# A change to a kernel

A Trainium2 kernel in Tile for eight cores. Each change is traced through the code before it is run; then its result is given, and at the end why.

## The inputs

From the reference program:

~~~python
kernel_name = 'mk_sandwich_d1_jaxref_r8_185eba'
~~~

The reference program's inputs, by name, type and shape, before any split over the cores:

~~~text
L0_attn_x: bfloat16 [8, 512, 128]
L0_attn_ln1_w: bfloat16 [128]
L0_attn_Wq: bfloat16 [128, 128]
L0_attn_Wk: bfloat16 [128, 128]
L0_attn_Wv: bfloat16 [128, 128]
L0_attn_rel_bias: bfloat16 [32, 16]
L0_attn_scale: bfloat16 [16]
L0_attn_Wo: bfloat16 [128, 128]
L0_attn_ln2_w: bfloat16 [128]
L0_attn_W1: bfloat16 [128, 512]
L0_attn_W2: bfloat16 [512, 128]
L0_ffn_router_w: bfloat16 [8, 128]
L0_ffn_gate_w: bfloat16 [8, 352, 128]
L0_ffn_up_w: bfloat16 [8, 352, 128]
L0_ffn_down_w: bfloat16 [8, 128, 352]
~~~

## The kernel

This version passes the check below. Lines that stand in the diff are not repeated here, as marked.

~~~python
# ... lines 1 to 6 stand in the diff
    get_dma_mask_from_physical,
    logical_to_physical_core_id,
)
BF = mybir.dt.bfloat16
F32 = mybir.dt.float32
AF = mybir.ActivationFunctionType
ALU = mybir.AluOpType
AX = mybir.AxisListType
ET = mybir.EngineType
CORES = ("core_a", "core_b", "hbm")
NSYNC = mybir.DependencyInfo(mybir.DependencyClass.NoSync, mybir.DependencyReason.DATA)
def input_shard_spec():
    return {
        "L0_attn_x": (CORES, None, None),
        "L0_ffn_gate_w": (CORES, None, None),
        "L0_ffn_up_w": (CORES, None, None),
        "L0_ffn_down_w": (CORES, None, None),
    }
def _bucket(d):
# ... lines 26 to 33 stand in the diff
    a[p, C_ID + p] = 1.0
    a[:, C_BLK:C_BLK + 128] = (p[:, None] // 8 == p[None, :] // 8)
# ... lines 36 to 231 stand in the diff
            if hf == 0:
                rounds = [(384, [(0, 0, 256, 0), (1, 128, 128, 256)])]
# ... lines 234 to 247 stand in the diff
                        pt = pp.tile([128, 2, 512], BF, name="pt", tag="pt")
                        sp = ps_s.tile([128, 2, 512], F32, name="ss", tag="s")
                        for (kb, qo, n, col) in parts:
                            for jj in range(2):
                                j = jp * 2 + jj
                                nc.tensor.matmul(out=sp[:, jj, col:col + n], lhsT=ktm[32 * j:32 * j + 32, c, kb * 128:(kb + 1) * 128],
                                                 rhs=qn[32 * j:32 * j + 32, q0 + qo:q0 + qo + n], start=True, stop=True, tile_position=(32 * j, 0))
                        last_exp[:] = [nc.scalar.activation(out=pt[:, :, :w], in_=sp[:, :, :w], func=AF.Exp)]
                        ei = c * 4 + jp * 2
                        if w == 384:
                            nc.vector.tensor_tensor(out=pt[:, :, 0:384], in0=pt[:, :, 0:384], in1=ee[:, ei:ei + 2, :], op=ALU.mult)
                        else:
# ... lines 260 to 342 stand in the diff
            nc.vector.tensor_copy(out=lg[:], in_=l_ps[:])
            mx = wk.tile([128, 2, 8], F32, name="mx")
            for t in range(2):
                nc.vector.max(out=mx[:, t, :], in_=lg[:, t, :])
            dl = wk.tile([128, 2, 8], F32, name="dl")
            nc.vector.tensor_tensor(out=dl[:], in0=lg[:], in1=mx[:, :, 0:1].broadcast_to([128, 2, 8]), op=ALU.subtract)
            ex = wk.tile([128, 2, 8], F32, name="ex")
            if hf == 0:
                last_exp[:] = [nc.scalar.activation(out=ex[:], in_=dl[:], func=AF.Exp)]
            else:
                th = wk.tile([128, 2, 8], F32, name="th")
                dep(nc.scalar.activation(out=th[:], in_=dl[:], func=AF.Tanh, scale=0.5), last_exp[0])
                dn = wk.tile([128, 2, 8], F32, name="dn")
                nc.vector.tensor_scalar(out=dn[:], in0=th[:], scalar1=-1.0, scalar2=1.0, op0=ALU.mult, op1=ALU.add)
                nc.vector.reciprocal(out=dn[:], in_=dn[:])
                nc.vector.scalar_tensor_tensor(out=ex[:], in0=th[:], scalar=1.0, in1=dn[:], op0=ALU.add, op1=ALU.mult)
            sm = wk.tile([128, 2], F32, name="sm")
            nc.vector.tensor_reduce(out=sm[:], in_=ex[:], axis=AX.X, op=ALU.add)
            rsm = wk.tile([128, 2], F32, name="rsm")
            nc.vector.reciprocal(out=rsm[:], in_=sm[:])
            mk = wk.tile([128, 2, 8], F32, name="mk")
            nc.vector.tensor_tensor(out=mk[:], in0=lg[:], in1=mx[:, :, 1:2].broadcast_to([128, 2, 8]), op=ALU.is_ge)
# ... lines 365 to 383 stand in the diff
            for e in range(8):
                for c in range(3):
                    n = 128 if c < 2 else 96
# ... lines 387 to 397 stand in the diff
                        if first is None:
# ... lines 399 to 439 stand in the diff
~~~

## The check

Each version is built for the chip and then run in the instruction-level simulator with its race detector on. The run must end, and the outputs must be finite and agree with the reference within bounds. A version can fail by a data race, a semaphore race, a deadlock, NaN or inf, wrong values, a read of memory that it has not written, or a refusal by the build. The simulator fills memory that was never written with NaN and refuses most reads of bytes that still belong to an earlier tile. Tile gives a tile its slot at its first write; tiles of one tag take their slots in the order in which the code first writes them, while other ready work may be reordered; a deadlock over slots is found when the kernel is built.

## Change 1, to the kernel above

~~~diff
--- before.py
+++ after.py
@@ -1,6 +1,7 @@
 import math
+from contextlib import ExitStack
+import ml_dtypes
 import numpy as np
-import ml_dtypes
 from concourse import bass, mybir
 from concourse.libnrt import (
     PhysicalAddress,
@@ -26,8 +27,8 @@
     if d < 16:
         return d
     return min(16 + int(np.float32(np.log(np.float32(d) / np.float32(16))) / np.float32(math.log(8.0)) * np.float32(16)), 31)
-C_ID, C_BLK, C_FLIP, C_SEL0, C_MASK = 0, 128, 256, 384, 512
-C_END = 516
+C_ID, C_BLK, C_SEL0, C_MASK = 0, 128, 256, 384
+C_END = 388
 def _consts():
     a = np.zeros((128, C_END), np.float32)
     p = np.arange(128)
@@ -36,196 +37,208 @@
     for c in range(4):
         a[:, C_MASK + c] = (p // 8) % 4 == c
     a[:, C_SEL0] = 1.0
-    a[p, C_FLIP + 127 - p] = 1.0
-    b = np.zeros((32, 384 + 1024), np.float32)
-    for i in range(128, 384):
-        d = i - 127
-        k = _bucket(d)
-        b[k, i] += 1.0
-        b[31, i] -= 1.0
+    b = np.zeros((64, 256), np.float32)
+    for i in range(256):
+        k = _bucket(i + 1)
+        for o in (0, 32):
+            b[o + k, i] += 1.0
+            b[o + 31, i] -= 1.0
+    s = np.zeros((8, 1024), np.float32)
     for e in range(8):
-        b[e, 384 + 128 * e: 384 + 128 * e + 128] = 1.0
-    return a.astype(ml_dtypes.bfloat16), b.astype(ml_dtypes.bfloat16)
+        s[e, 128 * e:128 * (e + 1)] = 1.0
+    return [v.astype(ml_dtypes.bfloat16) for v in (a, b, s)]
 def kernel(tc, ins, outs):
     nc = tc.nc
     x = ins["L0_attn_x"]
     out = outs[0]
-    ca, cb = _consts()
+    ca, cb, cs = _consts()
     ca_d = nc.inline_tensor(ca, name="ca_d")
     cb_d = nc.inline_tensor(cb, name="cb_d")
+    cs_d = nc.inline_tensor(cs, name="cs_d")
+    def raw(i):
+        return i.ins if hasattr(i, "ins") else i
     def dep(frm, to):
-        tc.add_manual_dep(frm.ins if hasattr(frm, "ins") else frm, (to.ins if hasattr(to, "ins") else to).name, NSYNC, reason="order")
-    from contextlib import ExitStack
+        tc.add_manual_dep(raw(frm), raw(to).name, NSYNC, reason="order")
     es = ExitStack()
     with es:
         cp = es.enter_context(tc.sbuf_pool(name="cp", bufs=1))
         wk = es.enter_context(tc.sbuf_pool(name="wk", bufs=2))
         pp = es.enter_context(tc.sbuf_pool(name="pp", bufs=8))
         dr = es.enter_context(tc.tile_pool(name="dr", bufs=1, space=bass.MemoryType.DRAM))
-        ps_y = es.enter_context(tc.psum_pool(name="ps_y", bufs=1))
-        ps_m = es.enter_context(tc.psum_pool(name="ps_m", bufs=2))
-        ps_o = es.enter_context(tc.psum_pool(name="ps_o", bufs=1))
         es2 = ExitStack()
-        ps_s = es2.enter_context(tc.psum_pool(name="ps_s", bufs=2))
+        ps_y = es2.enter_context(tc.psum_pool(name="ps_y", bufs=1))
+        ps_m = es2.enter_context(tc.psum_pool(name="ps_m", bufs=1))
+        ps_s = es2.enter_context(tc.psum_pool(name="ps_s", bufs=3))
+        misc = [ps_m]
+        def mtile(shape, dt=F32):
+            return misc[0].tile(shape, dt, name="mm", tag="m")
         mine = cp.tile([128, 1088], BF, name="mine")
         every = cp.tile([128, 8, 1088], BF, name="every")
-        gbuf = cp.tile([128, 8, 4, 128], BF, name="gbuf")
-        tcc = es.enter_context(tc.collective(replica_groups=[list(range(8))], shared_outs=[every[:], gbuf[:]], sems=2))
+        gb = [cp.tile([128, 8, 256], BF, name=f"gb{h}") for h in range(2)]
+        tcc = es.enter_context(tc.collective(replica_groups=[list(range(8))], shared_outs=[every[:], gb[0][:], gb[1][:]], sems=3))
         nc.scalar.preload_act_table_set("natural_log_exp_and_others")
         xs = cp.tile([128, 4, 128], BF, name="xs")
-        nc.sync.dma_start(out=xs[:], in_=x[0, :, :].rearrange("(t p) d -> p t d", p=128))
-        relb = cp.tile([32, 16], BF, name="relb")
-        nc.scalar.dma_start(out=relb[:], in_=ins["L0_attn_rel_bias"][:, :])
-        sc32 = cp.tile([32, 16], BF, name="sc32")
-        nc.scalar.dma_start(out=sc32[:], in_=ins["L0_attn_scale"][:].partition_broadcast(32))
-        cs2 = cp.tile([32, 1408], BF, name="cs2")
-        nc.scalar.dma_start(out=cs2[:, 0:384], in_=cb_d[:, 0:384])
+        nc.sync.dma_start(out=xs[:].rearrange("p (h t) d -> p h (t d)", h=2), in_=x[0, :, :].rearrange("(h p t) d -> p h (t d)", h=2, t=2))
+        rel2 = cp.tile([64, 16], BF, name="rel2")
+        nc.scalar.dma_start(out=rel2[0:32, :], in_=ins["L0_attn_rel_bias"][:, :])
+        nc.scalar.dma_start(out=rel2[32:64, :], in_=ins["L0_attn_rel_bias"][:, :])
+        sc64 = cp.tile([64, 16], BF, name="sc64")
+        nc.scalar.dma_start(out=sc64[:], in_=ins["L0_attn_scale"][:].partition_broadcast(64))
+        oh = cp.tile([64, 256], BF, name="oh")
+        nc.sync.dma_start(out=oh[:], in_=cb_d[:, :])
         cst = cp.tile([128, C_END], BF, name="cst")
         nc.sync.dma_start(out=cst[:], in_=ca_d[:, :])
         wqkv = cp.tile([128, 3, 128], BF, name="wqkv")
-        for i, n in enumerate(("Wq", "Wk", "Wv")):
-            nc.sync.dma_start(out=wqkv[:, i, :], in_=ins["L0_attn_" + n][:, :])
+        nc.gpsimd.dma_start(out=wqkv[:, 0, :], in_=ins["L0_attn_Wq"][:, :])
+        nc.gpsimd.dma_start(out=wqkv[:, 1, :], in_=ins["L0_attn_Wk"][:, :])
         ln1 = cp.tile([128, 1], BF, name="ln1")
         nc.sync.dma_start(out=ln1[:], in_=ins["L0_attn_ln1_w"][:].unsqueeze(1))
         sch = cp.tile([128, 1], BF, name="sch")
         nc.sync.dma_start(out=sch[:], in_=ins["L0_attn_scale"][:].unsqueeze(1).broadcast_to([16, 8]))
+        nc.gpsimd.dma_start(out=wqkv[:, 2, :], in_=ins["L0_attn_Wv"][:, :])
+        ga = cp.tile([128, 3, 128], BF, name="ga")
+        ua = cp.tile([128, 3, 128], BF, name="ua")
+        da = cp.tile([128, 352], BF, name="da")
+        wo = cp.tile([128, 128], BF, name="wo")
+        w1 = cp.tile([128, 512], BF, name="w1")
+        w2 = cp.tile([128, 4, 128], BF, name="w2")
         ln2 = cp.tile([128, 1], BF, name="ln2")
-        nc.gpsimd.dma_start(out=ln2[:], in_=ins["L0_attn_ln2_w"][:].unsqueeze(1))
-        wo = cp.tile([128, 128], BF, name="wo")
-        nc.gpsimd.dma_start(out=wo[:], in_=ins["L0_attn_Wo"][:, :])
-        w1 = cp.tile([128, 512], BF, name="w1")
-        nc.gpsimd.dma_start(out=w1[:], in_=ins["L0_attn_W1"][:, :])
-        w2 = cp.tile([128, 4, 128], BF, name="w2")
-        nc.gpsimd.dma_start(out=w2[:], in_=ins["L0_attn_W2"][:, :].rearrange("(c p) d -> p c d", p=128))
         rw = cp.tile([8, 128], BF, name="rw")
-        nc.gpsimd.dma_start(out=rw[:], in_=ins["L0_ffn_router_w"][:, :])
-        nc.gpsimd.dma_start(out=cs2[0:8, 384:1408], in_=cb_d[0:8, 384:1408])
+        selw = cp.tile([8, 1024], BF, name="selw")
+        fm = cp.tile([128, 8], F32, name="fm")
+        eps6 = cp.tile([128, 1], F32, name="eps6")
+        nc.vector.memset(eps6[:], 1e-6)
+        halfm = cp.tile([128, 2], F32, name="halfm")
+        nc.vector.memset(halfm[:], -0.5)
+        vx = cp.tile([128, 4, 16, 9], BF, name="vx")
+        nc.vector.memset(vx[:], 1.0)
+        fsb = cp.tile([16, 384], BF, name="fsb")
+        nc.vector.memset(fsb[:, 0:128], 0.0)
         ident = cst[:, C_ID:C_ID + 128]
         blk1 = cst[:, C_BLK:C_BLK + 128]
-        fm = cp.tile([128, 8], F32, name="fm")
-        nc.vector.tensor_copy(out=fm[:, 0:4], in_=cst[:, C_MASK:C_MASK + 4])
-        nc.vector.tensor_copy(out=fm[:, 4:5], in_=ln1[:])
-        nc.vector.tensor_copy(out=fm[:, 5:6], in_=ln2[:])
-        nc.vector.tensor_copy(out=fm[:, 6:7], in_=sch[:])
-        identf = cp.tile([128, 128], F32, name="identf")
-        nc.gpsimd.tensor_copy(out=identf[:], in_=ident)
-        eps6 = cp.tile([128, 1], F32, name="eps6")
-        nc.vector.memset(eps6[:], 1e-6)
-        halfm = cp.tile([128, 4], F32, name="halfm")
-        nc.vector.memset(halfm[:], -0.5)
-        st = wk.tile([128, 4, 6], F32, name="st")
-        mv = cp.tile([128, 4, 2], F32, name="mv")
-        for t in range(4):
-            nc.vector.bn_stats(out=st[:, t, :], in_=xs[:, t, :])
-        for t in range(4):
-            nc.vector.bn_aggr(out=mv[:, t, :], in_=st[:, t, :])
-        vv = wk.tile([128, 2, 4], F32, name="vv")
-        nc.vector.tensor_scalar(out=vv[:, 0, :], in0=mv[:, :, 1], scalar1=1.0 + 1e-6, scalar2=1e-11, op0=ALU.mult, op1=ALU.add)
-        nc.vector.tensor_scalar(out=vv[:, 1, :], in0=mv[:, :, 1], scalar1=1e-5, scalar2=None, op0=ALU.add)
-        rab = cp.tile([128, 2, 4], F32, name="rab")
-        nc.scalar.activation(out=vv[:], in_=vv[:], func=AF.Ln)
-        nc.scalar.activation(out=rab[:], in_=vv[:], func=AF.Exp, scale=-0.5)
-        xn = cp.tile([128, 4, 128], BF, name="xn")
-        xl = cp.tile([128, 4, 128], F32, name="xl")
-        xlb = cp.tile([128, 4, 128], BF, name="xlb")
-        for t in range(4):
-            nc.vector.tensor_scalar(out=xn[:, t, :], in0=xs[:, t, :], scalar1=mv[:, t, 0:1], scalar2=rab[:, 0, t:t + 1], op0=ALU.subtract, op1=ALU.mult)
-        xnp = ps_m.tile([128, 512], BF, name="mm", tag="m")
-        for t in range(4):
-            nc.tensor.transpose(out=xnp[:, t * 128:(t + 1) * 128], in_=xn[:, t, :], identity=ident)
-        xnT = cp.tile([128, 512], BF, name="xnT")
-        nc.vector.tensor_copy(out=xnT[:], in_=xnp[:])
-        xrp = ps_m.tile([128, 512], F32, name="mm", tag="m")
-        for t in range(4):
-            nc.tensor.matmul(out=xrp[:, t * 128:(t + 1) * 128], lhsT=xn[:, t, :], rhs=cst[:, C_FLIP:C_FLIP + 128], start=True, stop=True)
-        xnTr = cp.tile([128, 512], BF, name="xnTr")
-        nc.scalar.activation(out=xnTr[:], in_=xrp[:], func=AF.Copy)
-        wf = cp.tile([128, 3, 128], BF, name="wf")
-        nc.vector.tensor_scalar(out=wf[:], in0=wqkv[:], scalar1=fm[:, 4:5], scalar2=None, op0=ALU.mult)
-        rbs = cp.tile([32, 16], F32, name="rbs")
-        nc.vector.tensor_tensor(out=rbs[:].rearrange("b (c j) -> b c j", c=4), in0=relb[:].rearrange("b (j c) -> b c j", c=4), in1=sc32[:].rearrange("b (j c) -> b c j", c=4), op=ALU.mult)
-        ohf = cp.tile([32, 384], F32, name="ohf")
-        nc.gpsimd.tensor_copy(out=ohf[:], in_=cs2[:, 0:384])
-        fps = ps_m.tile([16, 384], F32, name="mm", tag="m")
-        nc.tensor.matmul(out=fps[:], lhsT=rbs[:], rhs=ohf[:], start=True, stop=True)
-        fsb = cp.tile([16, 384], BF, name="fsb")
-        nc.scalar.activation(out=fsb[:], in_=fps[:], func=AF.Exp)
-        nc.vector.memset(fsb[:, 0:128], 0.0)
+        rbs = cp.tile([64, 16], F32, name="rbs")
+        rbh = cp.tile([64, 16], BF, name="rbh")
+        perm = lambda a: a.rearrange("b (j c) -> b c j", c=4)
+        nc.vector.tensor_tensor(out=rbs[:].rearrange("b (c j) -> b c j", c=4), in0=perm(rel2[:]), in1=perm(sc64[:]), op=ALU.mult)
+        nc.vector.tensor_copy(out=rbh[:], in_=rbs[:])
+        nc.vector.tensor_tensor(out=rbh[32:64, :], in0=rbs[32:64, :], in1=rbh[32:64, :], op=ALU.subtract)
+        fps = mtile([16, 256])
+        nc.tensor.matmul(out=fps[:], lhsT=rbh[:], rhs=oh[:], start=True, stop=True)
+        nc.scalar.activation(out=fsb[:, 128:384], in_=fps[:], func=AF.Exp)
         fdr = dr.tile([16, 384], BF, name="fdr")
         nc.sync.dma_start(out=fdr[:], in_=fsb[:])
         ee = cp.tile([128, 16, 384], BF, name="ee")
         fap = fdr[:]
-        eload = []
         for c in range(4):
             src = bass.AP(fap.tensor, fap.offset + c * 4 * 384, [[1, 128], [384, 4], [1, 256]])
-            eload.append(nc.sync.dma_start(out=ee[:, c * 4:c * 4 + 4, 0:256], in_=src))
+            nc.sync.dma_start(out=ee[:, c * 4:c * 4 + 4, 0:256], in_=src)
             nc.gpsimd.tensor_copy(out=ee[:, c * 4:c * 4 + 4, 256:384], in_=ee[:, c * 4:c * 4 + 4, 0:128])
-        qk = {}
-        for i, n in ((0, "q"), (1, "k")):
-            q_ps = ps_s.tile([128, 2, 512], F32, name="ss", tag="s")
-            nc.tensor.matmul(out=q_ps[:, 0, :], lhsT=wf[:, i, :], rhs=(xnT if n == "q" else xnTr)[:], start=True, stop=True)
+        st = cp.tile([128, 4, 6], F32, name="st")
+        mv = cp.tile([128, 4, 2], F32, name="mv")
+        vv = cp.tile([128, 2, 4], F32, name="vv")
+        rab = cp.tile([128, 2, 4], F32, name="rab")
+        xn = cp.tile([128, 4, 128], BF, name="xn")
+        xl = cp.tile([128, 4, 128], F32, name="xl")
+        xlb = cp.tile([128, 4, 128], BF, name="xlb")
+        xnT = cp.tile([128, 512], BF, name="xnT")
+        xr = cp.tile([128, 512], BF, name="xr")
+        wf = cp.tile([128, 3, 128], BF, name="wf")
+        qn = cp.tile([128, 512], BF, name="qn")
+        kn = cp.tile([128, 512], BF, name="kn")
+        ktm = cp.tile([128, 4, 512], BF, name="ktm")
+        def rev(kb, n=1):
+            a = xnT[:]
+            pst = a.ap[0]
+            return bass.AP(a.tensor, a.offset + kb * 128 + 127, [list(pst), [128, n], [-1, 128]])
+        for hf in range(2):
+            h2 = slice(hf * 2, hf * 2 + 2)
+            for t in range(2):
+                nc.vector.bn_stats(out=st[:, hf * 2 + t, :], in_=xs[:, hf * 2 + t, :])
+            for t in range(2):
+                nc.vector.bn_aggr(out=mv[:, hf * 2 + t, :], in_=st[:, hf * 2 + t, :])
+            nc.vector.tensor_scalar(out=vv[:, 0, h2], in0=mv[:, h2, 1], scalar1=1.0 + 1e-6, scalar2=1e-11, op0=ALU.mult, op1=ALU.add)
+            nc.vector.tensor_scalar(out=vv[:, 1, h2], in0=mv[:, h2, 1], scalar1=1e-5, scalar2=None, op0=ALU.add)
+            nc.scalar.activation(out=vv[:, :, h2], in_=vv[:, :, h2], func=AF.Ln)
+            nc.scalar.activation(out=rab[:, :, h2], in_=vv[:, :, h2], func=AF.Exp, scale=-0.5)
+            for t in range(2):
+                b = hf * 2 + t
+                nc.vector.tensor_scalar(out=xn[:, b, :], in0=xs[:, b, :], scalar1=mv[:, b, 0:1], scalar2=rab[:, 0, b:b + 1], op0=ALU.subtract, op1=ALU.mult)
+            if hf == 0:
+                nc.vector.tensor_copy(out=fm[:, 4:5], in_=ln1[:])
+                nc.vector.tensor_scalar(out=wf[:, 0:2, :], in0=wqkv[:, 0:2, :], scalar1=fm[:, 4:5], scalar2=None, op0=ALU.mult)
+                nc.vector.tensor_copy(out=fm[:, 0:4], in_=cst[:, C_MASK:C_MASK + 4])
+                nc.vector.tensor_copy(out=fm[:, 6:7], in_=sch[:])
+            xnp = mtile([128, 2, 128], BF)
+            for t in range(2):
+                nc.tensor.transpose(out=xnp[:, t, :], in_=xn[:, hf * 2 + t, :], identity=ident)
+            hs = slice(hf * 256, hf * 256 + 256)
+            nc.vector.tensor_copy(out=xnT[:, hs].rearrange("p (q t) -> p t q", t=2), in_=xnp[:])
+            qk = ps_s.tile([128, 2, 512], F32, name="ss", tag="s")
+            nc.tensor.matmul(out=qk[:, 0, 0:256], lhsT=wf[:, 0, :], rhs=xnT[:, hs], start=True, stop=True)
+            nc.tensor.matmul(out=qk[:, 0, 256:512], lhsT=wf[:, 1, :], rhs=rev(hf * 2, 2), start=True, stop=True)
             sq = wk.tile([128, 512], BF, name="sq")
-            nc.scalar.activation(out=sq[:], in_=q_ps[:, 0, :], func=AF.Square)
-            nc.tensor.matmul(out=q_ps[:, 1, :], lhsT=blk1, rhs=sq[:], start=True, stop=True)
+            nc.scalar.activation(out=sq[:], in_=qk[:, 0, :], func=AF.Square)
+            nc.tensor.matmul(out=qk[:, 1, :], lhsT=blk1, rhs=sq[:], start=True, stop=True)
             rr = wk.tile([128, 512], F32, name="rr")
-            nc.scalar.activation(out=rr[:], in_=q_ps[:, 1, :], func=AF.Ln, bias=eps6[:])
+            nc.scalar.activation(out=rr[:], in_=qk[:, 1, :], func=AF.Ln, bias=eps6[:])
             nc.scalar.activation(out=rr[:], in_=rr[:], func=AF.Exp, scale=-0.5)
-            qn = cp.tile([128, 512], BF, name=n + "n")
-            if n == "q":
-                nc.vector.scalar_tensor_tensor(out=qn[:], in0=q_ps[:, 0, :], scalar=fm[:, 6:7], in1=rr[:], op0=ALU.mult, op1=ALU.mult)
-            else:
-                nc.vector.tensor_tensor(out=qn[:], in0=q_ps[:, 0, :], in1=rr[:], op=ALU.mult)
-            qk[n] = qn
-        ktm = cp.tile([128, 4, 512], BF, name="ktm")
-        for c in range(4):
-            nc.vector.tensor_scalar(out=ktm[:, c, :], in0=qk["k"][:], scalar1=fm[:, c:c + 1], scalar2=None, op0=ALU.mult)
-        qn = qk["q"]
-        vx = cp.tile([128, 4, 16, 9], BF, name="vx")
-        nc.vector.memset(vx[:], 1.0)
-        v_ps = ps_m.tile([128, 4, 128], F32, name="mm", tag="m")
-        for t in range(4):
-            nc.tensor.matmul(out=v_ps[:, t, :], lhsT=xnTr[:, t * 128:(t + 1) * 128], rhs=wf[:, 2, :], start=True, stop=True)
-        nc.vector.tensor_copy(out=vx[:, :, :, 0:8], in_=v_ps[:].rearrange("p k (h d) -> p k h d", h=16))
-        for t in range(4):
-            nc.gpsimd.tensor_scalar(out=xl[:, t, :], in0=xs[:, t, :], scalar1=mv[:, t, 0:1], scalar2=rab[:, 1, t:t + 1], op0=ALU.subtract, op1=ALU.mult)
-        nc.gpsimd.tensor_copy(out=xlb[:], in_=xl[:])
-        ga = cp.tile([128, 3, 128], BF, name="ga")
-        ua = cp.tile([128, 3, 128], BF, name="ua")
+            nc.vector.tensor_tensor(out=kn[:, hs], in0=qk[:, 0, 256:512], in1=rr[:, 256:512], op=ALU.mult)
+            nc.vector.tensor_scalar(out=ktm[:, 0, hs], in0=kn[:, hs], scalar1=fm[:, 0:1], scalar2=None, op0=ALU.mult)
+            nc.vector.scalar_tensor_tensor(out=qn[:, hs], in0=qk[:, 0, 0:256], scalar=fm[:, 6:7], in1=rr[:, 0:256], op0=ALU.mult, op1=ALU.mult)
+            for c in range(1, 4):
+                nc.vector.tensor_scalar(out=ktm[:, c, hs], in0=kn[:, hs], scalar1=fm[:, c:c + 1], scalar2=None, op0=ALU.mult)
+            if hf == 0:
+                nc.vector.tensor_scalar(out=wf[:, 2, :], in0=wqkv[:, 2, :], scalar1=fm[:, 4:5], scalar2=None, op0=ALU.mult)
+            nc.vector.tensor_copy(out=xr[:, hs].rearrange("p (n k) -> p n k", n=2), in_=rev(hf * 2, 2))
+            v_ps = mtile([128, 2, 128])
+            for t in range(2):
+                nc.tensor.matmul(out=v_ps[:, t, :], lhsT=xr[:, (hf * 2 + t) * 128:(hf * 2 + t + 1) * 128], rhs=wf[:, 2, :], start=True, stop=True)
+            nc.vector.tensor_copy(out=vx[:, h2, :, 0:8], in_=v_ps[:].rearrange("p k (h d) -> p k h d", h=16))
+        nc.gpsimd.dma_start(out=wo[:], in_=ins["L0_attn_Wo"][:, :])
+        nc.gpsimd.dma_start(out=w1[:], in_=ins["L0_attn_W1"][:, :])
+        nc.gpsimd.dma_start(out=w2[:], in_=ins["L0_attn_W2"][:, :].rearrange("(c p) d -> p c d", p=128))
+        nc.gpsimd.dma_start(out=ln2[:], in_=ins["L0_attn_ln2_w"][:].unsqueeze(1))
         for t, n in ((ga, "gate_w"), (ua, "up_w")):
             w = ins["L0_ffn_" + n]
             nc.gpsimd.dma_start(out=t[:, 0:2, :], in_=w[0, 0:256, :].rearrange("(c p) h -> p c h", p=128))
             nc.gpsimd.dma_start(out=t[0:96, 2, :], in_=w[0, 256:352, :])
-        da = cp.tile([128, 352], BF, name="da")
         nc.gpsimd.dma_start(out=da[:], in_=ins["L0_ffn_down_w"][0, :, :])
-        for i, t in ((0, ga), (1, ua)):
-            wp = ps_m.tile([128, 384], BF, name="mm", tag="m")
+        nc.gpsimd.dma_start(out=rw[:], in_=ins["L0_ffn_router_w"][:, :])
+        nc.gpsimd.dma_start(out=selw[:], in_=cs_d[:, :])
+        for t in range(4):
+            nc.gpsimd.tensor_scalar(out=xl[:, t, :], in0=xs[:, t, :], scalar1=mv[:, t, 0:1], scalar2=rab[:, 1, t:t + 1], op0=ALU.subtract, op1=ALU.mult)
+        nc.gpsimd.tensor_copy(out=xlb[:], in_=xl[:])
+        identf = cp.tile([128, 128], F32, name="identf")
+        nc.gpsimd.tensor_copy(out=identf[:], in_=ident)
+        nc.gpsimd.memset(mine[:, 960:1088], 0.0)
+        x1 = cp.tile([128, 4, 128], F32, name="x1")
+        w1f = cp.tile([128, 512], BF, name="w1f")
+        rT = cp.tile([128, 8], F32, name="rT")
+        last_exp = []
+        def weights():
+            for i, t in ((0, ga), (1, ua)):
+                wp = mtile([128, 384], BF)
+                for c in range(3):
+                    n = 128 if c < 2 else 96
+                    nc.tensor.transpose(out=wp[:, c * 128:c * 128 + n], in_=t[0:n, c, :], identity=ident[0:n, 0:n])
+                nc.vector.tensor_copy(out=mine[:, i * 352:(i + 1) * 352], in_=wp[:, 0:352])
+            wp = mtile([128, 384], BF)
             for c in range(3):
                 n = 128 if c < 2 else 96
-                nc.tensor.transpose(out=wp[:, c * 128:c * 128 + n], in_=t[0:n, c, :], identity=ident[0:n, 0:n])
-            nc.vector.tensor_copy(out=mine[:, i * 352:(i + 1) * 352], in_=wp[:, 0:352])
-        wp = ps_m.tile([128, 384], BF, name="mm", tag="m")
-        for c in range(3):
-            n = 128 if c < 2 else 96
-            nc.tensor.transpose(out=wp[0:n, c * 128:c * 128 + 128], in_=da[:, c * 128:c * 128 + n], identity=ident)
-        nc.gpsimd.memset(mine[:, 960:1088], 0.0)
-        nc.vector.tensor_copy(out=mine[:, 704:960], in_=wp[:, 0:256])
-        nc.vector.tensor_copy(out=mine[0:96, 960:1088], in_=wp[0:96, 256:384])
-        inc = tcc.remote_dma_broadcast_einops(every[:], mine[:], remote_sem=tcc.sems[0], repeat="R p f -> S p R f")
-        tcc.wait_inc(tcc.sems[0], inc, acquire=[every[:]])
-        w1f = cp.tile([128, 512], BF, name="w1f")
-        nc.vector.tensor_scalar(out=w1f[:], in0=w1[:], scalar1=fm[:, 5:6], scalar2=None, op0=ALU.mult)
-        rwf = cp.tile([8, 128], F32, name="rwf")
-        nc.vector.tensor_copy(out=rwf[:], in_=rw[:])
-        rtp = ps_m.tile([128, 8], F32, name="mm", tag="m")
-        nc.tensor.transpose(out=rtp[:], in_=rwf[:], identity=identf[0:8, 0:8])
-        rT = cp.tile([128, 8], F32, name="rT")
-        nc.vector.tensor_copy(out=rT[:], in_=rtp[:])
-        x1 = cp.tile([128, 4, 128], F32, name="x1")
-        last_exp = []
-        def rsqrt_pool(o, i, eps, n):
-            e = wk.tile([128, 4], F32, name="rse")
-            nc.vector.tensor_scalar(out=e[:, :n], in0=i, scalar1=eps, scalar2=None, op0=ALU.add)
-            nc.gpsimd.tensor_tensor(out=o, in0=e[:, :n], in1=halfm[:, :n], op=ALU.pow)
+                nc.tensor.transpose(out=wp[0:n, c * 128:c * 128 + 128], in_=da[:, c * 128:c * 128 + n], identity=ident)
+            nc.vector.tensor_copy(out=mine[:, 704:960], in_=wp[:, 0:256])
+            nc.vector.tensor_copy(out=mine[0:96, 960:1088], in_=wp[0:96, 256:384])
+            inc = tcc.remote_dma_broadcast_einops(every[:], mine[:], remote_sem=tcc.sems[0], repeat="R p f -> S p R f")
+            tcc.wait_inc(tcc.sems[0], inc, acquire=[every[:]])
+            nc.vector.tensor_copy(out=fm[:, 5:6], in_=ln2[:])
+            nc.vector.tensor_scalar(out=w1f[:], in0=w1[:], scalar1=fm[:, 5:6], scalar2=None, op0=ALU.mult)
+            rwf = cp.tile([8, 128], F32, name="rwf")
+            nc.vector.tensor_copy(out=rwf[:], in_=rw[:])
+            rtp = mtile([128, 8])
+            nc.tensor.transpose(out=rtp[:], in_=rwf[:], identity=identf[0:8, 0:8])
+            nc.vector.tensor_copy(out=rT[:], in_=rtp[:])
+        def rsqrt_pool(o, i, eps):
+            nc.gpsimd.scalar_tensor_tensor(out=o, in0=i, scalar=eps, in1=halfm[:], op0=ALU.add, op1=ALU.pow)
         def attention(hf):
             yp = ps_y.tile([128, 2, 16, 9], F32, name="yp", tag="yp")
             q0 = hf * 256
@@ -234,14 +247,12 @@
             else:
                 rounds = [(512, [(0, 0, 256, 0), (1, 0, 256, 256)]), (384, [(2, 0, 256, 0), (3, 128, 128, 256)])]
             first = []
-            if hf == 0:
-                for kb in range(4):
-                    mm = nc.tensor.matmul(out=yp[:, 0, :, :].rearrange("p h d -> p (h d)"), lhsT=cst[:, C_SEL0:C_SEL0 + 128],
-                                          rhs=vx[:, kb, :, :].rearrange("p h d -> p (h d)"), start=kb == 0, stop=False, skip_group_check=True)
-                    if kb == 0:
-                        first.append(mm)
-                    else:
-                        dep(mm, first[0])
+            def acc(o, l, r):
+                mm = nc.tensor.matmul(out=o, lhsT=l, rhs=r, start=not first, stop=False, skip_group_check=True)
+                if not first:
+                    first.append(mm)
+                else:
+                    dep(mm, first[0])
             for w, parts in rounds:
                 for c in range(4):
                     for jp in range(2):
@@ -260,83 +271,80 @@
                             nc.vector.tensor_tensor(out=pt[:, :, 256:384], in0=pt[:, :, 256:384], in1=ee[:, ei:ei + 2, 128:256], op=ALU.mult)
                         for (kb, qo, n, col) in parts:
                             for b in range(n // 128):
-                                qb = qo // 128 + b
                                 for jj in range(2):
                                     h = 4 * (jp * 2 + jj) + c
-                                    mm = nc.tensor.matmul(out=yp[:, qb, h, :], lhsT=pt[:, jj, col + b * 128:col + (b + 1) * 128], rhs=vx[:, kb, h, :],
-                                                          start=not first, stop=False, skip_group_check=True)
-                                    if not first:
-                                        first.append(mm)
-                                    else:
-                                        dep(mm, first[0])
+                                    acc(yp[:, qo // 128 + b, h, :], pt[:, jj, col + b * 128:col + (b + 1) * 128], vx[:, kb, h, :])
+            if hf == 0:
+                for kb in range(4):
+                    acc(yp[:, 0, :, :].rearrange("p h d -> p (h d)"), cst[:, C_SEL0:C_SEL0 + 128], vx[:, kb, :, :].rearrange("p h d -> p (h d)"))
+            return yp
+        def post(hf, yp):
+            b2 = slice(hf * 2, hf * 2 + 2)
+            late = hf == 1
             rd = wk.tile([128, 2, 16], F32, name="rd")
             nc.vector.reciprocal(out=rd[:], in_=yp[:, :, :, 8])
             yy = wk.tile([128, 2, 16, 8], BF, name="yy")
             nc.vector.tensor_tensor(out=yy[:], in0=yp[:, :, :, 0:8], in1=rd[:].unsqueeze(3).broadcast_to([128, 2, 16, 8]), op=ALU.mult)
-            yt_ps = ps_m.tile([128, 256], BF, name="mm", tag="m")
+            yt_ps = mtile([128, 256], BF)
             for t in range(2):
                 nc.tensor.transpose(out=yt_ps[:, t * 128:(t + 1) * 128], in_=yy[:, t, :, :].rearrange("p h d -> p (h d)"), identity=ident)
+            def evac(o, i):
+                if late:
+                    nc.scalar.activation(out=o, in_=i, func=AF.Copy)
+                else:
+                    nc.vector.tensor_copy(out=o, in_=i)
             yT = wk.tile([128, 256], BF, name="yT")
-            nc.vector.tensor_copy(out=yT[:], in_=yt_ps[:])
-            return yT
-        def post(hf, yT):
-            y2t_ps = ps_m.tile([128, 256], F32, name="mm", tag="m")
+            evac(yT[:], yt_ps[:])
+            y2t_ps = mtile([128, 256])
             nc.tensor.matmul(out=y2t_ps[:], lhsT=wo[:], rhs=yT[:], start=True, stop=False, skip_group_check=True)
             for t in range(2):
-                nc.tensor.matmul(out=y2t_ps[:, t * 128:(t + 1) * 128], lhsT=xlb[:, hf * 2 + t, :], rhs=ident, start=False, stop=True, skip_group_check=True)
+                nc.tensor.matmul(out=y2t_ps[:, t:256:2], lhsT=xlb[:, hf * 2 + t, :], rhs=ident, start=False, stop=True, skip_group_check=True)
             y2T = wk.tile([128, 256], BF, name="y2T")
-            nc.vector.tensor_copy(out=y2T[:], in_=y2t_ps[:])
-            o_ps = ps_m.tile([128, 2, 128], F32, name="mm", tag="m")
-            for t in range(2):
-                nc.tensor.matmul(out=o_ps[:, t, :], lhsT=yT[:, t * 128:(t + 1) * 128], rhs=wo[:], start=True, stop=True)
+            evac(y2T[:], y2t_ps[:])
+            o_ps = mtile([128, 2, 128])
+            for t in range(2):
+                nc.tensor.matmul(out=o_ps[:, t, :], lhsT=yT[:, t:256:2], rhs=wo[:], start=True, stop=True)
             y2 = wk.tile([128, 2, 128], F32, name="y2")
-            nc.vector.tensor_tensor(out=y2[:], in0=o_ps[:], in1=xl[:, hf * 2:hf * 2 + 2, :], op=ALU.add)
+            nc.vector.tensor_tensor(out=y2[:], in0=o_ps[:], in1=xl[:, b2, :], op=ALU.add)
             hT = wk.tile([128, 4, 256], BF, name="hT")
             for g in range(2):
-                h_ps = ps_m.tile([128, 2, 256], F32, name="mm", tag="m")
+                h_ps = mtile([128, 2, 256])
                 for i in range(2):
                     ch = g * 2 + i
                     nc.tensor.matmul(out=h_ps[:, i, :], lhsT=w1f[:, ch * 128:(ch + 1) * 128], rhs=y2T[:], start=True, stop=True)
-                nc.vector.tensor_scalar(out=hT[:, g * 2:g * 2 + 2, :], in0=h_ps[:], scalar1=0.0, scalar2=None, op0=ALU.max)
+                if late:
+                    nc.scalar.activation(out=hT[:, g * 2:g * 2 + 2, :], in_=h_ps[:], func=AF.Relu)
+                else:
+                    nc.vector.tensor_scalar(out=hT[:, g * 2:g * 2 + 2, :], in0=h_ps[:], scalar1=0.0, scalar2=None, op0=ALU.max)
             ssq = wk.tile([128, 2], F32, name="ssq")
-            junk = wk.tile([128, 128], F32, name="junk")
-            for t in range(2):
-                nc.vector.scalar_tensor_tensor(out=junk[:], in0=y2[:, t, :], scalar=1.0 / 128, in1=y2[:, t, :], op0=ALU.mult, op1=ALU.mult, accum_out=ssq[:, t:t + 1])
+            junk = wk.tile([128, 2, 128], F32, name="junk")
+            for t in range(2):
+                nc.vector.scalar_tensor_tensor(out=junk[:, t, :], in0=y2[:, t, :], scalar=1.0 / 128, in1=y2[:, t, :], op0=ALU.mult, op1=ALU.mult, accum_out=ssq[:, t:t + 1])
             r2 = wk.tile([128, 2], F32, name="r2")
-            rsqrt_pool(r2[:], ssq[:], 1e-6, 2)
-            z_ps = ps_m.tile([128, 2, 128], F32, name="mm", tag="m")
+            rsqrt_pool(r2[:], ssq[:], 1e-6)
+            z_ps = mtile([128, 2, 128])
             for t in range(2):
                 for ch in range(4):
-                    nc.tensor.matmul(out=z_ps[:, t, :], lhsT=hT[:, ch, t * 128:(t + 1) * 128], rhs=w2[:, ch, :], start=ch == 0, stop=ch == 3)
+                    nc.tensor.matmul(out=z_ps[:, t, :], lhsT=hT[:, ch, t:256:2], rhs=w2[:, ch, :], start=ch == 0, stop=ch == 3)
             aa = wk.tile([128, 2, 128], F32, name="aa")
             for t in range(2):
                 nc.vector.scalar_tensor_tensor(out=aa[:, t, :], in0=z_ps[:, t, :], scalar=r2[:, t:t + 1], in1=y2[:, t, :], op0=ALU.mult, op1=ALU.add)
-            def norm(src, eps):
-                s6 = wk.tile([128, 2, 6], F32, name="s6")
-                m2 = wk.tile([128, 2, 2], F32, name="m2")
-                for t in range(2):
-                    nc.vector.bn_stats(out=s6[:, t, :], in_=src(t))
-                for t in range(2):
-                    nc.vector.bn_aggr(out=m2[:, t, :], in_=s6[:, t, :])
-                rs = wk.tile([128, 2], F32, name="rs")
-                rsqrt_pool(rs[:], m2[:, :, 1], eps, 2)
-                return m2, rs
-            m2, rs = norm(lambda t: aa[:, t, :], 1e-5)
+            m2, rs = norm(lambda t: aa[:, t, :])
             for t in range(2):
                 nc.vector.tensor_scalar(out=aa[:, t, :], in0=aa[:, t, :], scalar1=m2[:, t, 0:1], scalar2=rs[:, t:t + 1], op0=ALU.subtract, op1=ALU.mult)
-            nc.vector.tensor_tensor(out=x1[:, hf * 2:hf * 2 + 2, :], in0=aa[:], in1=xs[:, hf * 2:hf * 2 + 2, :], op=ALU.add)
-            m2, rs = norm(lambda t: x1[:, hf * 2 + t, :], 1e-5)
+            nc.vector.tensor_tensor(out=x1[:, b2, :], in0=aa[:], in1=xs[:, b2, :], op=ALU.add)
+            m2, rs = norm(lambda t: x1[:, hf * 2 + t, :])
             xh = wk.tile([128, 2, 128], F32, name="xh")
             for t in range(2):
                 nc.vector.tensor_scalar(out=xh[:, t, :], in0=x1[:, hf * 2 + t, :], scalar1=m2[:, t, 0:1], scalar2=rs[:, t:t + 1], op0=ALU.subtract, op1=ALU.mult)
-            xh_ps = ps_m.tile([128, 2, 128], F32, name="mm", tag="m")
+            xh_ps = mtile([128, 2, 128])
             for t in range(2):
                 nc.tensor.transpose(out=xh_ps[:, t, :], in_=xh[:, t, :], identity=identf[:])
             xhTf = wk.tile([128, 256], F32, name="xhTf")
             nc.vector.tensor_copy(out=xhTf[:], in_=xh_ps[:])
             xhT = wk.tile([128, 256], BF, name="xhT")
             nc.gpsimd.tensor_copy(out=xhT[:], in_=xhTf[:])
-            l_ps = ps_m.tile([128, 2, 8], F32, name="mm", tag="m")
+            l_ps = mtile([128, 2, 8])
             for t in range(2):
                 nc.tensor.matmul(out=l_ps[:, t, :], lhsT=xhTf[:, t * 128:(t + 1) * 128], rhs=rT[:], start=True, stop=True)
             lg = wk.tile([128, 2, 8], F32, name="lg")
@@ -365,19 +373,33 @@
             nc.vector.tensor_tensor(out=mk[:], in0=mk[:], in1=ex[:], op=ALU.mult)
             wts = wk.tile([128, 2, 8], BF, name="wts")
             nc.vector.tensor_tensor(out=wts[:], in0=mk[:], in1=rsm[:].unsqueeze(2).broadcast_to([128, 2, 8]), op=ALU.mult)
-            wt_ps = ps_m.tile([8, 2, 128], BF, name="mm", tag="m")
+            wt_ps = mtile([8, 2, 128], BF)
             for t in range(2):
                 nc.tensor.transpose(out=wt_ps[:, t, :], in_=wts[:, t, :], identity=ident)
             wT = wk.tile([8, 256], BF, name="wT")
             nc.vector.tensor_copy(out=wT[:], in_=wt_ps[:])
             xw = wk.tile([128, 8, 256], BF, name="xw")
             for ep in range(4):
-                wb_ps = ps_m.tile([128, 2, 256], F32, name="mm", tag="m")
+                wb_ps = mtile([128, 2, 256])
                 for i in range(2):
                     e = ep * 2 + i
-                    nc.tensor.matmul(out=wb_ps[:, i, :], lhsT=cs2[0:8, 384 + 128 * e:384 + 128 * (e + 1)], rhs=wT[:], start=True, stop=True)
-                nc.vector.tensor_tensor(out=xw[:, ep * 2:ep * 2 + 2, :], in0=wb_ps[:], in1=xhT[:].unsqueeze(1).broadcast_to([128, 2, 256]), op=ALU.mult)
+                    nc.tensor.matmul(out=wb_ps[:, i, :], lhsT=selw[:, 128 * e:128 * (e + 1)], rhs=wT[:], start=True, stop=True)
+                src = wb_ps
+                if late:
+                    src = wk.tile([128, 2, 256], BF, name="wbs")
+                    nc.scalar.activation(out=src[:], in_=wb_ps[:], func=AF.Copy)
+                nc.vector.tensor_tensor(out=xw[:, ep * 2:ep * 2 + 2, :], in0=src[:], in1=xhT[:].unsqueeze(1).broadcast_to([128, 2, 256]), op=ALU.mult)
             return xhT, xw
+        def norm(src):
+            s6 = wk.tile([128, 2, 6], F32, name="s6")
+            m2 = wk.tile([128, 2, 2], F32, name="m2")
+            for t in range(2):
+                nc.vector.bn_stats(out=s6[:, t, :], in_=src(t))
+            for t in range(2):
+                nc.vector.bn_aggr(out=m2[:, t, :], in_=s6[:, t, :])
+            rs = wk.tile([128, 2], F32, name="rs")
+            rsqrt_pool(rs[:], m2[:, :, 1], 1e-5)
+            return m2, rs
         def moe(hf, xhT, xw, ob):
             mo = ps_o.tile([128, 2, 128], F32, name="mo", tag="mo")
             first = None
@@ -387,11 +409,16 @@
                     gu = ps_g.tile([128, 2, 256], F32, name="gu")
                     nc.tensor.matmul(out=gu[0:n, 0, :], lhsT=every[:, e, c * 128:c * 128 + n], rhs=xhT[:], start=True, stop=True)
                     nc.tensor.matmul(out=gu[0:n, 1, :], lhsT=every[:, e, 352 + c * 128:352 + c * 128 + n], rhs=xw[:, e, :], start=True, stop=True)
-                    sg = wk.tile([128, 256], BF, name="sg", bufs=4)
+                    sg = wk.tile([128, 256], BF, name="sg", bufs=5)
                     si = nc.scalar.activation(out=sg[0:n, :], in_=gu[0:n, 0, :], func=AF.Silu)
                     dep(si, last_exp[0])
-                    hh = wk.tile([128, 256], BF, name="hh", bufs=4)
-                    nc.vector.tensor_tensor(out=hh[0:n, :], in0=gu[0:n, 1, :], in1=sg[0:n, :], op=ALU.mult)
+                    hh = wk.tile([128, 256], BF, name="hh", bufs=5)
+                    if (e * 3 + c) % 4 == 3:
+                        ub = wk.tile([128, 256], BF, name="ub", bufs=2)
+                        nc.scalar.activation(out=ub[0:n, :], in_=gu[0:n, 1, :], func=AF.Copy)
+                        nc.gpsimd.tensor_tensor(out=hh[0:n, :], in0=ub[0:n, :], in1=sg[0:n, :], op=ALU.mult)
+                    else:
+                        nc.vector.tensor_tensor(out=hh[0:n, :], in0=gu[0:n, 1, :], in1=sg[0:n, :], op=ALU.mult)
                     for t in range(2):
                         mm = nc.tensor.matmul(out=mo[:, t, :], lhsT=hh[0:n, t * 128:(t + 1) * 128], rhs=every[0:n, e, 704 + c * 128:704 + (c + 1) * 128],
                                               start=first is None, stop=(e == 7 and c == 2), skip_group_check=True)
@@ -399,41 +426,40 @@
                             first = mm
                         elif e == 0 and c == 0:
                             dep(mm, first)
-            s6 = wk.tile([128, 2, 6], F32, name="s6")
-            m2 = wk.tile([128, 2, 2], F32, name="m2")
-            for t in range(2):
-                nc.vector.bn_stats(out=s6[:, t, :], in_=mo[:, t, :])
-            for t in range(2):
-                nc.vector.bn_aggr(out=m2[:, t, :], in_=s6[:, t, :])
-            rs = wk.tile([128, 2], F32, name="rs")
-            rsqrt_pool(rs[:], m2[:, :, 1], 1e-5, 2)
+            m2, rs = norm(lambda t: mo[:, t, :])
             un = wk.tile([128, 2, 128], F32, name="un")
             for t in range(2):
                 nc.vector.tensor_scalar(out=un[:, t, :], in0=mo[:, t, :], scalar1=m2[:, t, 0:1], scalar2=rs[:, t:t + 1], op0=ALU.subtract, op1=ALU.mult)
-            nc.vector.tensor_tensor(out=ob[:, hf * 2:hf * 2 + 2, :], in0=un[:], in1=x1[:, hf * 2:hf * 2 + 2, :], op=ALU.add)
-        ob = cp.tile([128, 4, 128], BF, name="ob")
-        pr = []
-        for hf in range(2):
-            yT = attention(hf)
-            pr.append(post(hf, yT))
+            nc.vector.tensor_tensor(out=ob[:], in0=un[:], in1=x1[:, hf * 2:hf * 2 + 2, :], op=ALU.add)
+        def send(hf, ob):
+            obf = ob[:].rearrange("p t d -> p (t d)")
+            for arm in tc.SwitchCoreId([ET.Pool, ET.SP], n=512):
+                rank = arm.logical % 8
+                me = int(arm) % 128
+                if rank == 0:
+                    tot = 0
+                    for r in range(1, 8):
+                        s = logical_to_physical_core_id(arm.logical + r, arm.node_id_4, trn_type="TRN2")
+                        tot += bin(get_dma_mask_from_physical(s, me)).count("1")
+                    nc.sync.dma_start(out=out[0, hf * 256:(hf + 1) * 256, :].rearrange("(p t) d -> p (t d)", t=2), in_=obf)
+                    tcc.wait_inc(tcc.sems[1 + hf], tot, acquire=[gb[hf][:]])
+                    nc.sync.dma_start(out=out[1:8, hf * 256:(hf + 1) * 256, :].rearrange("r (p t) d -> p r (t d)", t=2), in_=gb[hf][:, 1:8, :])
+                else:
+                    dst = logical_to_physical_core_id(arm.logical - rank, arm.node_id_4, trn_type="TRN2")
+                    pa = PhysicalAddress.from_phys(dst)
+                    tcc.remote_dma(gb[hf][:, rank, :], obf, remote_sem=tcc.sems[1 + hf], pid=pa.pnc, routing_id=pa.rid,
+                                   dma_engine_mask=get_dma_mask_from_physical(me, dst))
+        yp0 = attention(0)
+        weights()
+        pr0 = post(0, yp0)
+        yp1 = attention(1)
         es2.close()
-        ps_g = es.enter_context(tc.psum_pool(name="ps_g", bufs=4))
-        for hf in range(2):
-            moe(hf, *pr[hf], ob)
-        for arm in tc.SwitchCoreId([ET.Pool, ET.SP], n=512):
-            rank = arm.logical % 8
-            me = int(arm) % 128
-            if rank == 0:
-                tot = 0
-                dst = me
-                for r in range(1, 8):
-                    s = logical_to_physical_core_id(arm.logical + r, arm.node_id_4, trn_type="TRN2")
-                    tot += bin(get_dma_mask_from_physical(s, dst)).count("1")
-                nc.sync.dma_start(out=out[0, :, :].rearrange("(t p) d -> p t d", p=128), in_=ob[:])
-                tcc.wait_inc(tcc.sems[1], tot, acquire=[gbuf[:]])
-                nc.sync.dma_start(out=out[1:8, :, :].rearrange("r (t p) d -> p r t d", p=128), in_=gbuf[:, 1:8, :, :])
-            else:
-                dst = logical_to_physical_core_id(arm.logical - rank, arm.node_id_4, trn_type="TRN2")
-                pa = PhysicalAddress.from_phys(dst)
-                tcc.remote_dma(gbuf[:, rank, :, :], ob[:], remote_sem=tcc.sems[1], pid=pa.pnc, routing_id=pa.rid,
-                               dma_engine_mask=get_dma_mask_from_physical(me, dst))
+        misc[0] = es.enter_context(tc.psum_pool(name="ps_m2", bufs=2, reuse_waits="tile"))
+        ps_o = es.enter_context(tc.psum_pool(name="ps_o", bufs=1, reuse_waits="tile"))
+        ps_g = es.enter_context(tc.psum_pool(name="ps_g", bufs=5, reuse_waits="tile"))
+        pr1 = post(1, yp1)
+        obs = [cp.tile([128, 2, 128], BF, name=f"ob{h}") for h in range(2)]
+        moe(0, *pr0, obs[0])
+        send(0, obs[0])
+        moe(1, *pr1, obs[1])
+        send(1, obs[1])
~~~

### Trace

1. Hunks in order.
 - Imports move.
 - Constants: `C_FLIP` goes, `C_SEL0`=256, `C_MASK`=384, `C_END`=388. `b` becomes (64,256); a new `s` is (8,1024).
 - Pools: `ps_y`, `ps_m` (bufs 1) and `ps_s` (bufs 3) sit in `es2`; `mtile` uses tag "m". `gbuf` becomes `gb[0]`, `gb[1]`, with `sems=3`.
 - Inputs: `xs` rows become h*256+2p+t. The bias table is split in high and low parts, and keys are reversed by `rev`.
 - The prelude runs per half; `weights()` is moved after `attention(0)`.
 - `rsqrt_pool` is one Pool instruction.
 - `attention`: the `C_SEL0` products move to the end. It returns `yp`, and `post` reads it.
 - `post`: strided columns `t:256:2`, and ScalarE evacuations when `late`.
 - `moe`: bufs 5, and a Pool product on every fourth trip.
 - `send` runs per half. `es2.close()` stands before `post(1, yp1)`; the new pools are `ps_m2`, `ps_o` and `ps_g`.

2. Constants. `cst[:, C_SEL0:C_SEL0+128]` is columns 256..383, where only column 256 is one; masks are 384..387. `b` index i stands for distance i+1, and `fps` goes to `fsb[:, 128:384]`, so fsb column j stands for j-127, as before. Columns 0..127 come from the memset. The largest `src` index in a row is 127+255=382, below 384. Closed.

3. Bias split. `rbh` rows 0..31 hold bf16(rbs). Rows 32..63 become `rbs[32:64] - rbh[32:64]`, the remainder, since both halves of `rel2` and `sc64` hold the same data. Both SBUF inputs start at partition 32, one quadrant. `oh` repeats at offsets 0 and 32, so K=64 sums high and low. The error stays well under a bf16 step of the result.

4. Token order. `xs[p, hf*2+t]` is token hf*256+2p+t. The transpose gives `xnp[d,t,p]`, and the copy through `"p (q t) -> p t q"` writes column 2q+t, so `xnT` is in natural order. `rev(0,2)` starts at 127 with steps [128,2],[-1,128]: 127..0, then 255..128. `rev(2,2)` starts at 383 and ends at 384, inside 512. Only dim 0 carries partitions, as the Trainium skill's SBUF page requires. Does ee still fit? Key 127-p and query i give distance p+i-127, which is the index of step 2. It does.

5. Can a backward step be tracked and fed to TensorE? The ranges are in bounds and `xnT` of the half is written by the copy just before. How the builder computes an overlap for a negative step is not printed; the Trainium skill speaks of steps ±1 on VectorE and gives no ban for the moving operand. Some risk remains.

6. `qk` bank. Two `start=True` matmuls fill columns 0..255 and 256..511 of one bank. The second clears bits, not data, by the Trainium skill's PSUM page, and neither accumulates further. The sums go to the next bank, `qk[:,1,:]`. `sq` and `rr` cover all 512 columns. VectorE takes one PSUM input each time.

7. V and masks. `wf[:,2,:]` is scaled at hf=0 before its first `v_ps`; `fm[:,4:5]`, `0:4` and `6:7` are written at hf=0 before their readers. `vx` is set to one entirely, then columns 0..7 are overwritten. `fm[:,5:6]` is written in `weights()` before `w1f`. All named bytes have writers.

8. PSUM space. First phase: yp has 288 fp32, 1152 bytes, one bank; m takes one; s is 4096 bytes × 3, six banks. Total 8. Second phase: `ps_m2` 2, `mo` 1, `gu` 2048 bytes × 5. Total 8. It fits exactly.

9. One slot for "m": can two tiles have to be live at once? In order: `fps`→exp, `xnp`→copy, `v_ps`→copy, each `wp`→`mine`, `rtp`→`rT`. In `post`: yt, y2t, o, h twice, z, xh, l, wt, wb four times, each evacuated into SBUF before the next in code. No later tile is needed to release an earlier one. No cycle.

10. Accumulation in `yp`. The first `acc` has `start=True` on nine columns and clears the whole bank's bits on all quadrants; all others have `dep(mm, first[0])`. Clear columns are overwritten, then added to. The four `C_SEL0` products add the sum over 512 keys to partition 0, query 0, whose ordinary weights are zero. Any order after the first gives the same sum.

11. `post(0)`. `y2t_ps[:, t:256:2]` receives `xlb` of tokens 2p+t, matching the natural columns of `yT`. `lhsT=yT[:, t:256:2]` and `hT[:, ch, t:256:2]` return to [p,t], where `xl`, `y2`, `x1` and `xs` agree. After `xh_ps` columns are t*128+p, used alike by logits, `wT`, `xw` and `mo`. The output view `(p t) d -> p (t d)` restores tokens.

12. wk slots, bufs 2. `xhT` and `xw` of both halves are live together: two tiles, two slots. `s6`, `m2` and `rs` are consumed per `norm`. `norm` is defined before the calls run. Default tags: could `name=f"gb{h}"` collapse to one slot in `cp`? The passing code made `qn = cp.tile(..., name=n + "n")` twice with bufs=1 and kept both live, so names separate them.

13. New operands. `nc.gpsimd.scalar_tensor_tensor` reads `ssq` or `m2` and `halfm`, all SBUF. The Trainium skill does not list this operation for GpSimd nor forbid it; `pow` there was already used. The Pool product reads `ub` and `sg`, both SBUF, so no PSUM reaches Pool. ScalarE's Relu and Copy read PSUM and write SBUF. `wbs` is only a bf16 rounding of already bf16 weights.

14. `yp1` after `es2.close()`. Can a new tile overwrite it before `reciprocal` and `yy` read it? Entered in order, the pools give yp bank 0, m bank 1, s banks 2..7; then `ps_m2` 0..1, `ps_o` 2, `ps_g` 3..7. The first `ps_m2` tile is `yt_ps`, whose transpose needs `yy`, which is the last reader of `yp1`. So by data flow no write into bank 0 or 1 precedes the reads. A tile's release depends on all its accessors, later ones included, and that release needs only `yy`, so no slot cycle arises. Whether the builder rejects an access after its pool's close is not printed.

15. `ps_g` and `ps_o` take banks of `sp` tiles. The last `sp` readers are attention(1)'s exps, which need nothing from `moe`. Silu's `dep` on `last_exp[0]` points the same way.

16. Sends. `gb[hf][:, rank, :]` is [128,256], as is `obf`. Rank 0 waits for `tot` on `sems[1+hf]`, a separate semaphore per half, so half 1 cannot satisfy half 0's wait. Ranks 1 to 7 wait for nothing from rank 0 after the weight broadcast, which precedes `moe(0)`. Rank 0's wait in `send(0)` therefore ends. `obs[0]` and `obs[1]` are distinct tiles.

17. Removed names: `cs2`, `xnTr`, `ohf`, `gbuf` and `rsqrt_pool`'s fourth argument have no remaining printed use. `selw` replaces `cs2` with rows 0..7 loaded by DMA.

18. Weighing. No certain fault emerges. The riskiest access is the read of `yp1` after `es2.close()`, closed by `yy` being an input of the transpose into `yt_ps`. Remaining doubts are builder rules: use after a pool's close, the reversed access pattern and the Pool instruction. A pass is forecast, with refusal by the build as the next likeliest.

Verdict before the run: it passes the check (chance of passing: 70 in 100).

### Result

The version was refused by the build.

~~~text
ValueError: I-462: Engine Pool is invalid for TensorScalarPtr instruction. Must be DVE. A scalar_tensor_tensor runs only on the Vector engine (DVE), and the compiler refuses the program. Use nc.vector.scalar_tensor_tensor
~~~

## Trying a fix

The build refuses a `TensorScalarPtr` instruction on Pool and says that a `scalar_tensor_tensor` runs only on the Vector engine. The only such call on `nc.gpsimd` in the printed code is the one line of `rsqrt_pool`, which change 1 put in place of a Vector add and a Pool `tensor_tensor` with `pow`. `post` calls it directly, and `norm` calls it for `post` and `moe`, so one line serves every use. Step 13 only doubted the operation. A repair has to supply (i + eps) to the power -0.5 without that instruction on Pool. Moving the line to `nc.vector` would put `pow` on an engine where no printed passing line runs it. The former pair, fitted to the new two-column `halfm`, uses only forms that passed. The other printed Pool computations are `tensor_copy`, `memset`, `tensor_scalar` and `tensor_tensor`.

~~~diff
--- before.py
+++ after.py
@@ -239,5 +239,7 @@
             nc.vector.tensor_copy(out=rT[:], in_=rtp[:])
         def rsqrt_pool(o, i, eps):
-            nc.gpsimd.scalar_tensor_tensor(out=o, in0=i, scalar=eps, in1=halfm[:], op0=ALU.add, op1=ALU.pow)
+            e = wk.tile([128, 2], F32, name="rse")
+            nc.vector.tensor_scalar(out=e[:], in0=i, scalar1=eps, scalar2=None, op0=ALU.add)
+            nc.gpsimd.tensor_tensor(out=o, in0=e[:], in1=halfm[:], op=ALU.pow)
         def attention(hf):
             yp = ps_y.tile([128, 2, 16, 9], F32, name="yp", tag="yp")
~~~

Both instructions stood in the passing kernel with the same operators, and all operands are [128, 2] in SBUF. The tile `rse` costs eight bytes per partition in each of two slots, and its only reader follows at once, so no slot cycle arises. The refusal may have hidden a later one: the read of `yp1` after `es2.close()`, the reversed pattern of `rev`, or a race over the reused PSUM banks. These doubts keep the forecast at a moderate pass. Chance of passing: 72 in 100.

The patched version passed the check.

The pass confirms that the refused line was the only fault the check finds. The patched version was not run on a chip. The patch cures the fault for the check by computing the same add and power in two accepted instructions. It gives up the fusion into one Pool instruction and puts the add back on VectorE. The rest of change 1 stays, and no other printed Pool call needs mending. The eight bytes named above are the data of `rse`: Tile pads an SBUF slot to 32 bytes per partition, and the two slots still fit.

## Why change 1 failed

The deciding rule comes from the build's message: a `scalar_tensor_tensor`, there called `TensorScalarPtr`, runs only on the Vector engine. The message objects to the kind of instruction on Pool and names no ALU operation and no operand. Before the change `rsqrt_pool` kept clear of the rule, because its add was a `tensor_scalar` on VectorE and only the power ran on Pool, as a `tensor_tensor`.

On a chip. The build refuses this version, so no program exists and nothing reaches a chip.

The trace in hindsight. Step 13 went wrong. It passed on because "`pow` there was already used", and so took a permitted ALU operation as evidence for a different instruction. The printed code gave a warning: the old `rsqrt_pool` had only a `tensor_tensor` on Pool, and every other printed `scalar_tensor_tensor` is on `nc.vector`. That could raise the doubt, which step 18 did name, without settling it.

Step 1 described the line as "one Pool instruction" and left its kind unnamed. Step 14's open question about `yp1` after `es2.close()` and step 5's about the reversed pattern are answered for the check by the patched version, which keeps both.

To carry over. When a change fuses two operations into one instruction on GpSimd, check that this instruction kind is allowed on that engine: `scalar_tensor_tensor` is VectorE only, even where `tensor_scalar`, or `tensor_tensor` with `pow`, is accepted on Pool.
